# A change to a kernel

A Trainium2 kernel in raw Bass. Each change is traced through the code before it is run; then its result is given, and at the end why.

## The inputs

The reference program's inputs, by name, type and shape:

~~~text
x: float32 [8, 256, 256]
ctx_1024: float32 [8, 77, 256]
L0_attn_Wq: float32 [256, 16, 64]
L0_attn_Wkv_down: float32 [256, 64]
L0_attn_Wk_up: float32 [64, 16, 64]
L0_attn_Wv_up: float32 [64, 16, 64]
L0_attn_Wout: float32 [16, 64, 256]
L0_xattn_q_w: float32 [256, 256]
L0_xattn_q_b: float32 [256]
L0_xattn_kv_w: float32 [512, 256]
L0_xattn_kv_b: float32 [512]
L0_xattn_qn_w: float32 [16]
L0_xattn_qn_b: float32 [16]
L0_xattn_kn_w: float32 [16]
L0_xattn_kn_b: float32 [16]
L0_xattn_out_w: float32 [256, 256]
L0_xattn_out_b: float32 [256]
L0_ffn_gate_w: float32 [8, 256]
L0_ffn_w_gate: float32 [8, 1024, 256]
L0_ffn_w_up: float32 [8, 1024, 256]
L0_ffn_w_down: float32 [8, 256, 1024]
L1_attn_wq: float32 [256, 1024]
L1_attn_wk: float32 [256, 1024]
L1_attn_wv: float32 [256, 1024]
L1_attn_wo: float32 [1024, 256]
L1_attn_rel_emb: float32 [32, 16]
L1_xattn_Wq: float32 [256, 256]
L1_xattn_Wkv: float32 [512, 256]
L1_xattn_Wout: float32 [256, 256]
L1_xattn_bout: float32 [256]
L1_ffn_norm1_w: float32 [256]
L1_ffn_norm2_w: float32 [256]
L1_ffn_wq: float32 [256, 256]
L1_ffn_wk: float32 [256, 256]
L1_ffn_wv: float32 [256, 256]
L1_ffn_wo: float32 [256, 256]
L1_ffn_router_w: float32 [256, 8]
L1_ffn_sh_gate: float32 [256, 512]
L1_ffn_sh_up: float32 [256, 512]
L1_ffn_sh_down: float32 [512, 256]
L1_ffn_e_gate: float32 [8, 256, 512]
L1_ffn_e_up: float32 [8, 256, 512]
L1_ffn_e_down: float32 [8, 512, 256]
~~~

## The kernel

This version passes the check below. Parts that the changes do not touch are left out, as marked.

~~~python
from contextlib import ExitStack
import concourse.bass as bass
from concourse import mybir
F32 = mybir.dt.float32
F32R = mybir.dt.float32r
BF16 = mybir.dt.bfloat16
I32 = mybir.dt.int32
U32 = mybir.dt.uint32
ALU = mybir.AluOpType
ACT = mybir.ActivationFunctionType
AX_X = mybir.AxisListType.X
P = 128
B = 8
S = 256
D = 256
H = 16
TT = S // P
KD = D // P
# ... lines 19 to 43 left out
        self.eng, self.sem, self.before, self.n = eng, sem, before, 0
# ... lines 45 to 52 left out
def make_constants(nc, ctx):
    ident = ctx.enter_context(nc.sbuf_tensor("ident", [P, P], F32))
# ... lines 55 to 58 left out
    sums = nc.dram_tensor("moe_sums", [B * S + P, D], F32).ap()
# ... lines 60 to 79 left out
def context_stage(nc, name, kind, consts, x_in, x_out, w):
    ident = consts[0]
    HD = 16
    rope = kind == "rope"
    NST = 4
    N = B * NST
    RX = 6
    NF = 3
# ... lines 88 to 93 left out
    with ExitStack() as ctx:
        def sb(n, shape, dt=F32):
            return ctx.enter_context(nc.sbuf_tensor(f"{name}_{n}", shape, dt))
        sem = Semaphores(nc, name)
        ctx.callback(sem.close)
        xb = sb("xb", [P, RX, TT, D])
        xT = sb("xT", [P, 2, KD, S], F32R)
        cb = sb("cb", [P, CT, D])
        cT = sb("cT", [P, 2, KD, KB + 2], F32R)
        raw = sb("raw", [P, KD, 3 * D])
        raw_o = sb("raw_o", [P, KD, D])
        wv = sb("wv", [P, 2, KD, D], F32R)
        wo = sb("wo", [P, 2, KD, D], F32R)
        qs = sb("qs", [P, 2, NST, S])
        keys = sb("keys", [P, NST, KB])
        vs = sb("vs", [P, B, H // 2, 4, HD])
# ... lines 110 to 114 left out
        oT = sb("oT", [P, 2, KD, S], F32R)
# ... lines 116 to 125 left out
            wq = sb("wq", [P, 2, KD, D], F32R)
# ... lines 127 to 151 left out
        psS = ctx.enter_context(nc.psum_tensor(f"{name}_psS", [P, 2, 512], F32))
        psK = ctx.enter_context(nc.psum_tensor(f"{name}_psK", [P, 2, 512], F32))
        psO = ctx.enter_context(nc.psum_tensor(f"{name}_psO", [P, 512], F32))
        psF = ctx.enter_context(nc.psum_tensor(f"{name}_psF", [P, NF, 512], F32))
        c_in, kv_in, q_in, o_in, small_in, rows_in = (sem(k + "_in") for k in ("c", "kv", "q", "o", "small", "rows"))
        w_centred, w_high, w_ready = sem("w_centred"), sem("w_high"), sem("w_ready")
# ... lines 158 to 160 left out
        item_ready, item_high = sem("item_ready"), sem("item_high")
        item_taken = [sem(f"item_taken{n}") for n in range(NF)]
# ... lines 163 to 205 left out
        ORDER = list(FRONT) + [(("top",), 0)]
# ... lines 207 to 212 left out
        NUMBER = {key: n for n, key in enumerate(ORDER)}
# ... lines 214 to 220 left out
        def bank(what, b):
            return psF[:, NUMBER[what, b] % NF, :]
# ... lines 223 to 253 left out
            def load_x(b):
                sp.dma_start(xb[:, b % RX, :, :], x_in[b, :, :, :]).then_inc(x_in_sem[b % RX], 16)
# ... lines 256 to 368 left out
            def terms(out, pairs, begun=False):
                n = 3 * len(pairs)
                for j, (l, r) in enumerate(pairs):
                    for k, (a, c) in enumerate(((0, 0), (0, 1), (1, 0))):
                        last = pe.matmul(out, l(a), r(c), start=(not begun and j + k == 0), stop=(3 * j + k == n - 1))
                return last
# ... lines 375 to 748 left out
            def take(what, b):
                ps, sm = bank(what, b), gone(what, b)
                if what[0] == "xT":
                    dve.wait_ge(item_high, HIGHS[what, b] + 1)
                    dve.tensor_tensor(xT[:, 1, :, :].rearrange("p c s -> p (c s)"), ps[:],
                                      xT[:, 0, :, :].rearrange("p c s -> p (c s)"), ALU.subtract).then_inc(sm, 1)
                elif what[0] == "cT":
                    n = sum(rows_of(i) for i in range(2 * what[1], min(2 * what[1] + 2, CT)))
                    at = slice(what[1] * S, what[1] * S + n)
                    dve.wait_ge(item_high, HIGHS[what, b] + 1)
                    dve.tensor_tensor(cT[:, 1, :, at], ps.rearrange("p (c k) -> p c k", c=KD)[:, :, 0:n], cT[:, 0, :, at],
                                      ALU.subtract).then_inc(sm, 1)
                elif what[0] == "out":
                    t = what[1]
                    dve.wait_ge(item_ready, ready(what, b))
                    dve.wait_ge(res_ready, b + 1)
                    if b:
                        dve.wait_ge(x_ready, b)
                    dve.tensor_tensor(y[:, t, :], ps[:, 0:D], res[:, b % 2, t, :], ALU.add).then_inc(sm, 1)
# ... lines 768 to 908 left out
def narrow_stage(nc, name, kind, consts, x_in, x_out, w, extra_out=None):
    ident = consts[0]
# ... lines 911 to 913 left out
    KP = CTX if ctxed else P
    KT = 1 if ctxed else TT
    KEYS = KP * KT
    KE = KEYS + KEYS % 2
    QK = S + KEYS
    NST = 4
    N = B * NST
    RX = 6 if rope else 5
    RV = 3
    NF = 3 if ctxed else 1
    with ExitStack() as ctx:
        def sb(n, shape, dt=F32):
            return ctx.enter_context(nc.sbuf_tensor(f"{name}_{n}", shape, dt))
        sem = Semaphores(nc, name)
        ctx.callback(sem.close)
        xb = sb("xb", [P, RX, TT, D])
        xT = sb("xT", [P, 2, KD, S], F32R)
        raw = sb("raw", [P, KD, 3 * D])
        raw_o = sb("raw_o", [P, KD, D])
        wv = sb("wv", [P, 2, KD, D], F32R)
        wo = sb("wo", [P, 2, KD, D], F32R)
        qk = sb("qk", [P, 2, NST, QK])
        vs = sb("vs", [P, RV, KT, H // 2, 4, HD])
# ... lines 937 to 941 left out
        oT = sb("oT", [P, 2, KD, S], F32R)
# ... lines 943 to 954 left out
            wq = sb("wq", [P, 2, KD, D], F32R)
# ... lines 956 to 989 left out
        psS = ctx.enter_context(nc.psum_tensor(f"{name}_psS", [P, 2 if ctxed else 4, 512], F32))
        psK = ctx.enter_context(nc.psum_tensor(f"{name}_psK", [P, 2, 512], F32))
        psO = ctx.enter_context(nc.psum_tensor(f"{name}_psO", [P, 512], F32))
        psF = ctx.enter_context(nc.psum_tensor(f"{name}_psF", [P, NF, 512], F32))
        w_in, w_scaled, w_high, w_ready = sem("w_in"), sem("w_scaled"), sem("w_high"), sem("w_ready")
# ... lines 995 to 997 left out
        item_ready, item_high = sem("item_ready"), sem("item_high")
        item_taken = [sem(f"item_taken{n}") for n in range(NF)]
# ... lines 1000 to 1020 left out
        elif ctxed:
            FRONT = (("xT",), ("cT",), ("qk", 0), ("qk", 1), ("v",), ("qk", 2), ("qk", 3))
# ... lines 1023 to 1025 left out
        else:
            FRONT = (("xT",), ("qk", 0), ("qk", 1), ("v",), ("qk", 2), ("qk", 3))
# ... lines 1028 to 1033 left out
        ORDER = [(f, 0) for f in FRONT] + [(f, 1) for f in EARLY] + [(("top",), 0)]
# ... lines 1035 to 1040 left out
        NUMBER = {key: n for n, key in enumerate(ORDER)}
# ... lines 1042 to 1047 left out
        def bank(what, b):
            return psF[:, NUMBER[what, b] % NF, :]
# ... lines 1050 to 1052 left out
        def _(sp):
            def load_x(b):
                sp.dma_start(xb[:, b % RX, :, :], x_in[b, :, :, :]).then_inc(x_in_sem[b % RX], 16)
# ... lines 1056 to 1201 left out
        def _(pe):
            def terms(out, pairs, begun=False):
                n = 3 * len(pairs)
                for j, (l, r) in enumerate(pairs):
                    for k, (a, c) in enumerate(((0, 0), (0, 1), (1, 0))):
                        last = pe.matmul(out, l(a), r(c), start=(not begun and j + k == 0), stop=(3 * j + k == n - 1))
                return last
            def item(what, b):
# ... lines 1210 to 1219 left out
                if what[0] == "xT":
# ... lines 1221 to 1224 left out
                    src = xs[:] if rms else xb[:, b % RX, :, :]
# ... lines 1226 to 1234 left out
                elif what[0] == "qk":
# ... lines 1236 to 1239 left out
                    src = cT if ctxed else xT
# ... lines 1241 to 1272 left out
                elif what[0] == "v":
                    pe.wait_ge(w_ready, 3)
                    src = cT if ctxed else xT
# ... lines 1276 to 1384 left out
        def _(act):
# ... lines 1386 to 1391 left out
            for c in range(KD):
                for j in range(2):
                    if rope:
                        for o in range(2):
                            ins = act.activation((wq, wk)[j][:, 0, c, o * P:(o + 1) * P].rearrange("p (r j d) -> p j r d", r=2, j=4),
# ... lines 1397 to 1405 left out
            def take(what, b):
                ps, sm = bank(what, b), gone(what, b)
                act.wait_ge(item_ready, ready(what, b))
                if what[0] == "xT":
                    act.activation(xT[:, 0, :, :].rearrange("p c s -> p (c s)"), ps[:], ACT.Copy).then_inc(item_high, 1)
                elif what[0] == "cT":
                    if b == 0:
                        act.wait_ge(c_zeroed, 1)
                    act.activation(cT[:, 0, :, 0:CTX], ps[:, 0:KD * CTX].rearrange("p (c k) -> p c k", c=KD), ACT.Copy)\
                        .then_inc(item_high, 1)
                elif what[0] == "qk":
                    if (what[1], b) == (0, 0):
                        act.wait_ge(rows_set, 5)
                    act.activation(qk[:, b % 2, what[1], :], ps[:, 0:QK], ACT.Identity, bias=row16[:, 0:1]).then_inc(sm, 1)
                elif what[0] == "q":
                    if b:
                        act.wait_ge(q_normed, b)
                    act.activation(qc[:].rearrange("p t h d -> p (t h d)"), ps[:], ACT.Copy).then_inc(sm, 1)
                elif what[0] == "kv":
                    if b:
                        act.wait_ge(k_normed, b)
                    act.activation(kc[0:KP, :, :].rearrange("p h d -> p (h d)"), ps[0:KP, 0:D], ACT.Copy)
                    act.activation(vs[0:KP, b % RV, 0, :, 0:4:3, :],
                                   ps[0:KP, D:2 * D].rearrange("p (h r d) -> p h r d", r=2, d=HD), ACT.Copy).then_inc(sm, 1)
                elif what[0] == "kT":
                    act.activation(qk[:, b % 2, :, S:QK], ps[:, 0:NST * KEYS].rearrange("p (n k) -> p n k", n=NST), ACT.Copy)\
                        .then_inc(sm, 1)
                elif what[0] == "qT":
                    act.activation(qk[:, b % 2, 2 * what[1]:2 * what[1] + 2, 0:S], ps[:].rearrange("p (r q) -> p r q", r=2),
                                   ACT.Copy).then_inc(sm, 1)
                elif what[0] == "v":
                    for t in range(KT):
                        ins = act.activation(vs[0:KP, b % RV, t, :, 0:4:3, :],
                                             ps[0:KP, t * D:(t + 1) * D].rearrange("p (h r d) -> p h r d", r=2, d=HD), ACT.Copy)
                    ins.then_inc(sm, 1)
# ... lines 1441 to 1448 left out
            def scale_x(b):
# ... lines 1450 to 1452 left out
                for t in range(TT):
                    ins = act.activation(xs[:, t, :], xb[:, b % RX, t, :], ACT.Copy, scale=frstd[:, t:t + 1])
# ... lines 1455 to 1479 left out
        def _(dve):
# ... lines 1481 to 1538 left out
            for c in range(KD):
                for j in range(2):
                    if rope:
                        n += 1
                        dve.wait_ge(w_high, n)
                        dst = (wq, wk)[j][:, :, c, :].rearrange("p z (o r j d) -> p z o j r d", o=2, r=2, j=4)
                        src = raw[:, c, j * D:(j + 1) * D].rearrange("p (o j r d) -> p o j r d", o=2, j=4, r=2)
                        for o in range(2):
                            last = dve.tensor_tensor(dst[:, 1, o, :, :, :], src[:, o, :, :, :], dst[:, 0, o, :, :, :], ALU.subtract)
                    for r in range(0 if rope else 2):
                        n += 1
                        dve.wait_ge(w_high, n)
                        dst = wqk[:, :, c, j, :, :, 0:HD].rearrange("p z (o r) j d -> p z o r j d", r=2)[:, :, :, r, :, :]
                        src = raw[:, c, j * D:(j + 1) * D].rearrange("p (o j r d) -> p o j r d", o=2, j=4, r=2)[:, :, :, r, :]
# ... lines 1553 to 1561 left out
            def take(what, b):
                ps, sm = bank(what, b), gone(what, b)
                if what[0] == "xT":
                    dve.wait_ge(item_high, HIGHS[what, b] + 1)
                    dve.tensor_tensor(xT[:, 1, :, :].rearrange("p c s -> p (c s)"), ps[:],
                                      xT[:, 0, :, :].rearrange("p c s -> p (c s)"), ALU.subtract).then_inc(sm, 1)
                elif what[0] == "cT":
                    dve.wait_ge(item_high, HIGHS[what, b] + 1)
                    dve.tensor_tensor(cT[:, 1, :, 0:CTX], ps[:, 0:KD * CTX].rearrange("p (c k) -> p c k", c=KD),
                                      cT[:, 0, :, 0:CTX], ALU.subtract).then_inc(sm, 1)
                elif what[0] == "out":
                    dve.wait_ge(item_ready, ready(what, b))
                    if ctxed:
                        dve.wait_ge(res_ready, b + 1)
                    elif b:
                        dve.wait_ge(x_stored, 32 * b)
                    r = res[:, b % 2, :, :] if ctxed else xb[:, b % RX, :, :]
                    dve.tensor_tensor(y[:].rearrange("p t d -> p (t d)"), ps[:], r.rearrange("p t d -> p (t d)"), ALU.add)\
                        .then_inc(sm, 1)
            def row_max(n, pair):
                dve.wait_ge(s_ready[pair], n + 1)
                if n >= 2:
                    dve.wait_ge(item_ready, ready(("top",), n - 2))
# ... lines 1585 to 1589 left out
            def shift(n):
                b, st = divmod(n, NST)
                dve.wait_ge(item_ready, ready(("top",), n))
                q = qk[:, b % 2, st, 0:S]
                dve.tensor_tensor(q, bank(("top",), n)[:, 0:S], q, ALU.add).then_inc(q_shifted, 1)
            def out_norm(o):
                dve.wait_ge(r_ready, 2 * o + 2)
                dve.reciprocal(rinv[:, o % 2, :], psO[:, S:2 * S]).then_inc(r_inverse, 1)
# ... lines 1598 to 1600 left out
                dve.tensor_tensor(oN[:, o % 2, :], psO[:, 0:S], rinv[:, o % 2, :], ALU.mult).then_inc(o_norm, 1)
# ... lines 1602 to 1639 left out
            def scale_heads(b):
# ... lines 1641 to 1647 left out
                if b:
                    dve.wait_ge(item_ready, ready(("kT",), b - 1))
# ... lines 1650 to 1693 left out
def wide_stage(nc, name, kind, consts, x_in, x_out, w):
    ident, ident_bf, mask_bf = consts[:3]
    latent = kind == "latent"
    HD = 64
    NP = H // 2
# ... lines 1699 to 1703 left out
    RX = 4
    RP = 3
    with ExitStack() as ctx:
        def sb(n, shape, dt=F32):
            return ctx.enter_context(nc.sbuf_tensor(f"{name}_{n}", shape, dt))
        sem = Semaphores(nc, name)
        ctx.callback(sem.close)
        xb = sb("xb", [P, RX, TT, D])
        xT = sb("xT", [P, 2, KD, S], F32R)
# ... lines 1713 to 1717 left out
        oT = sb("oT", [P, 2, NP, S], F32R)
        wo = sb("wo", [P, 2, NP, D], F32R)
# ... lines 1720 to 1726 left out
        if latent:
            later = sb("later", [P, 2 * P])
            raw_q = sb("raw_q", [P, KD, H * HD])
            raw_k = sb("raw_k", [64, H * HD])
            raw_v = sb("raw_v", [64, H * HD])
            raw_o = sb("raw_o", [P, NP, D])
            raw_d = sb("raw_d", [P, KD, 64])
            wqT = sb("wqT", [P, NP, D])
            bk = sb("bk", [P, NP, P])
            bv = sb("bv", [P, NP, P])
            wq = sb("wq", [P, 2, KD, NP, P], F32R)
            wd = sb("wd", [P, 2, KD, P], F32R)
            qT = sb("qT", [P, 2, NP, S])
            latT = sb("latT", [P, 2, S])
            lat = sb("lat", [P, 2, TT, 64])
        else:
            stage = sb("stage", [P, 2, NP, 2, S])
            raw = {k: stage[:, n // 2, 4 * (n % 2):4 * (n % 2) + 4, :, :].rearrange("p a b c -> p (a b c)")
                   for n, k in enumerate("qkvo")}
            qk = stage
            wqkv = {k: sb("w" + k, [P, 2, KD, H * HD], F32R) for k in "qkv"}
            vs = sb("vs", [P, 2, TT, H * HD])
            onehot = probs[0:32, 0, 0, :]
            emb = probs[0:32, 0, 1, 0:H]
# ... lines 1751 to 1754 left out
            homes = [ap.rearrange("p (h k) -> p h k", k=3 * P) for ap in
                     (vs[:, 0, :, :].rearrange("p t d -> p (t d)")[:, 0:15 * P], bias_up[:].rearrange("p h k -> p (h k)"),
                      vs[:, 1, :, :].rearrange("p t d -> p (t d)")[:, 0:15 * P],
                      pT[:].rearrange("p a b c -> p (a b c)")[:, 0:6 * P])]
            loads, upside_down = [], []
            for home in homes:
                loads.append((len(upside_down), home))
                upside_down += [home[:, n, :] for n in range(home.shape[1])]
            load_of = [max(n for n, (first, _) in enumerate(loads) if first <= h) for h in range(H)]
        psS = ctx.enter_context(nc.psum_tensor(f"{name}_psS", [P, 4, 512], F32))
# ... lines 1765 to 1771 stand in the diff
        diag_out = sem("diag_out")
        small_in, raw_in, lowered = sem("small_in"), [sem(f"raw_in_{k}") for k in "qkvo"], [sem(f"lowered_{k}") for k in "qkvo"]
        bias_in, bias_made = [sem(f"bias_in{n}") for n in range(4)], sem("bias_made")
        item_ready, item_high, item_taken = sem("item_ready"), sem("item_high"), sem("item_taken")
        s_ready, s_max, p_exp = sem("s_ready"), sem("s_max"), sem("p_exp")
# ... lines 1777 to 1783 left out
        if latent:
            FRONT = (("xT",), ("latT",), ("q", 0), ("lat",), ("q", 1), ("q", 2), ("q", 3))
            PLAN = {(0, 1): ("xT",), (1, 0): ("latT",), (1, 1): ("out",), (2, 0): ("lat",), (3, 0): ("q", 0),
                    (4, 0): ("q", 1), (5, 0): ("q", 2), (6, 0): ("q", 3)}
        else:
            FRONT = (("xT",), ("qk", 0), ("qk", 1), ("qk", 2), ("v", 0, 0), ("v", 1, 0), ("qk", 3), ("qk", 4),
                     ("qk", 5), ("qk", 6), ("qk", 7), ("v", 0, 1), ("v", 1, 1))
            PLAN = {(0, 1): ("xT",), (1, 0): ("qk", 0), (1, 1): ("out",), (2, 1): ("qk", 1),
                    (3, 0): ("qk", 2), (3, 1): ("v", 0, 0), (4, 0): ("v", 1, 0), (4, 1): ("qk", 3), (5, 0): ("qk", 4),
                    (5, 1): ("qk", 5), (6, 0): ("qk", 6), (6, 1): ("qk", 7), (7, 0): ("v", 0, 1), (7, 1): ("v", 1, 1)}
        ORDER = [(f, 0) for f in FRONT]
# ... lines 1795 to 1797 left out
                at = b - 1 if what[0] == "out" else b + 1
                if 0 <= at < B:
                    SLOTS[b, p, half] = len(ORDER)
                    ORDER.append((what, at))
# ... lines 1802 to 1822 stand in the diff
                    src = w["w" + k].rearrange("(c p) k -> p c k", p=P)
                    sp.dma_start(raw[k].rearrange("p (c k) -> p c k", c=src.shape[1]), src).then_inc(raw_in[n], 16)
                    if k == "k":
                        sp.wait_ge(pre_taken, 1)
                        sp.dma_start(w["diag"], diag).then_inc(diag_out, 16)
                sp.wait_ge(diag_out, 16)
                for n, (first, home) in enumerate(loads):
                    sp.dma_start(home, bass.AP(tensor=w["diag"].tensor, offset=first * 512,
                                               ap=[[1, P], [512, home.shape[1]], [1, 3 * P]])).then_inc(bias_in[n], 16)
            for b in range(1, RX - 1):
                load_x(b)
# ... lines 1834 to 1840 left out
        def _(pool):
            pool.memset(minus_half[:], -0.5).then_inc(halves, 1)
            if latent:
                pool.memset(bk[:], 0.0).then_inc(pre_zeroed, 1)
                pool.memset(bv[:], 0.0).then_inc(pre_zeroed, 1)
# ... lines 1846 to 1849 left out
            else:
# ... lines 1851 to 1854 left out
                for n, k in ((2, "v"), (3, "o")):
                    dst = wo if k == "o" else wqkv[k]
                    pool.wait_ge(pre_high, n + 1)
                    pool.tensor_tensor(dst[:, 1, :, :].rearrange("p a b -> p (a b)"), raw[k],
                                       dst[:, 0, :, :].rearrange("p a b -> p (a b)"), ALU.subtract).then_inc(lowered[n], 1)
            pool.wait_ge(halves, 3 if latent else 2)
# ... lines 1861 to 1875 left out
            for g in range(G):
                if g + 1 < G:
                    normalize(g + 1)
                if g % NP == 3 and g >= NP:
                    root(g // NP - 1)
            root(B - 1)
        @block.tensor
        def _(pe):
            def terms(out, pairs, start=True, stop=True):
                n = 3 * len(pairs)
                for j, (l, r) in enumerate(pairs):
# ... lines 1887 to 1922 stand in the diff
                for h in range(H):
                    pe.wait_ge(bias_in[load_of[h]], 16)
                    if h >= 2:
# ... lines 1926 to 1953 stand in the diff
                    pe.wait_ge(lowered[0], 1)
# ... lines 1955 to 1967 stand in the diff
                    pe.wait_ge(o_taken, (b + 1) * NP)
                    if latent:
                        pe.wait_ge(w_ready, 9)
# ... lines 1971 to 1977 stand in the diff
                b, p = divmod(g, NP)
                slot = 2 * (g % 2)
                if latent:
                    pe.wait_ge(item_taken, max(taken(("q", p // 2), b), taken(("latT",), b)))
                else:
                    pe.wait_ge(item_taken, taken(("qk", p), b))
                if g >= 2:
                    pe.wait_ge(s_max, g - 1)
                for t in range(TT):
                    rows = slice(t * P, (t + 1) * P)
                    for j in range(2):
                        r = slice(64 * j, 64 * j + 64)
                        if latent:
                            last = pe.matmul(psS[:, slot + j, P * t:P * t + KEYS[t]], qT[r, b % 2, p, rows],
                                             latT[r, b % 2, 0:KEYS[t]], start=True, stop=True)
                        else:
                            last = pe.matmul(psS[:, slot + j, t * S:(t + 1) * S], qk[r, b % 2, p, 0, rows],
# ... lines 1995 to 2008 left out
            def values(g):
                b, p = divmod(g, NP)
# ... lines 2011 to 2013 left out
                pe.wait_ge(item_taken, taken(("lat",), b) if latent else
                           max(taken(("v", 0, p // 4), b), taken(("v", 1, p // 4), b)))
                for k in range(TT):
                    q0 = P * k if latent else 0
                    for j in range(2):
                        v = lat[:, b % 2, k, :] if latent else vs[:, b % 2, k, (2 * p + j) * HD:(2 * p + j + 1) * HD]
# ... lines 2020 to 2026 stand in the diff
            scores(0)
            scores(1)
            for g in range(G):
                b, p = divmod(g, NP)
                if g + 2 < G:
                    scores(g + 2)
                if (b, p, 0) in SLOTS:
                    item(*ORDER[SLOTS[b, p, 0]])
                turn(g)
                if (b, p, 1) in SLOTS:
                    item(*ORDER[SLOTS[b, p, 1]])
                if g:
                    values(g - 1)
            values(G - 1)
            item(("out",), B - 1)
        @block.scalar
# ... lines 2043 to 2052 stand in the diff
                                   psS[:, quarter, :], ACT.Copy).then_inc(pre_taken, 1)
                act.wait_ge(pre_zeroed, 2)
                for n, (dst, scale) in enumerate(((bk, 0.125), (bv, 1.0))):
                    act.wait_ge(pre_ready, 5 + n)
                    for j in range(2):
# ... lines 2058 to 2063 stand in the diff
                    split(wq[:, 0, c, p0:p0 + 4, :].rearrange("p a k -> p (a k)"), psS[:, quarter, :])
                for quarter in range(4):
                    act.wait_ge(pre_ready, 11 + quarter)
                    split(wo[:, 0, 2 * quarter:2 * quarter + 2, :].rearrange("p a d -> p (a d)"), psS[:, quarter, :])
            else:
                act.wait_ge(pre_ready, 1)
                act.activation(diag, psT[0:H, 0, :], ACT.Copy).then_inc(pre_taken, 1)
# ... lines 2071 to 2094 stand in the diff
                if g >= RP:
                    act.wait_ge(t_ready, g - RP + 1)
                for j in range(2):
                    for t in range(TT):
                        at = slice(SEG[t], SEG[t] + KEYS[t])
                        ins = act.activation(probs[:, r, j, at], sbias[:, g % 2, j, at], ACT.Exp,
                                             bias=nmx[:, r, j, t:t + 1], scale=-1.0,
                                             accum_out=sums[:, r, j, t:t + 1])
                ins.then_inc(p_exp, 1)
            def take_out(g):
                act.wait_ge(o_ready, g + 1)
# ... lines 2106 to 2112 stand in the diff
            for g in range(G):
                b, p = divmod(g, NP)
                if g >= 2:
                    take_out(g - 2)
                for half in range(2):
                    if (b, p, half) in SLOTS:
                        what, at = ORDER[SLOTS[b, p, half]]
                        if what[0] != "out":
                            take(what, at)
                    if half == 0 and g + 2 < G:
                        exponential(g + 2)
            take_out(G - 2)
# ... lines 2125 to 2151 stand in the diff
                    dve.tensor_copy(bias[:, h, :], psT[:, h % 2, 0:3 * P]).then_inc(bias_made, 1)
            def row_max(g):
                r, slot = g % RP, 2 * (g % 2)
                dve.wait_ge(s_ready, g + 1)
                if g >= 2:
                    dve.wait_ge(p_exp, g - 1)
                for j in range(2):
                    for t in range(TT):
                        a = (TT - 1 - t) * P
                        at = slice(SEG[t], SEG[t] + KEYS[t])
                        added = later[:, a:2 * P] if latent else bias[:, 2 * (g % NP) + j, a:a + S]
# ... lines 2163 to 2171 left out
            def copy_turned(g):
# ... lines 2173 to 2175 left out
                dve.tensor_copy(pT[:, g % 2, :, :].rearrange("p j (k r c) -> p r (j k) c", r=2, c=64),
                                psT[:, :, 0:PW].rearrange("p r (n c) -> p r n c", c=64)).then_inc(t_taken, 1)
            def out_low(g):
                dve.wait_ge(o_high, g + 1)
                dve.tensor_tensor(oT[:, 1, g % NP, :], psO[:, 0:S], oT[:, 0, g % NP, :], ALU.subtract).then_inc(o_taken, 1)
            def take(what, b):
                if what[0] == "xT":
                    dve.wait_ge(item_high, HIGHS[what, b] + 1)
                    dve.tensor_tensor(xT[:, 1, :, :].rearrange("p c s -> p (c s)"), psF[:],
                                      xT[:, 0, :, :].rearrange("p c s -> p (c s)"), ALU.subtract).then_inc(item_taken, 1)
                elif what[0] == "out":
                    dve.wait_ge(item_ready, taken(what, b))
                    dve.tensor_tensor(y[:].rearrange("p t d -> p (t d)"), psF[:],
                                      xb[:, b % RX, :, :].rearrange("p t d -> p (t d)"), ALU.add).then_inc(item_taken, 1)
            step = Chain(dve, ln_step, 0)
            def spread(b):
                dve.wait_ge(item_taken, taken(("out",), b))
# ... lines 2193 to 2199 left out
            def finish(b):
                dve.wait_ge(rs_done, b + 1)
                if b:
                    dve.wait_ge(x_stored, 16 * b)
                for t in range(TT):
# ... lines 2205 to 2212 stand in the diff
                dve.wait_ge(halves, 3)
            row_max(0)
            row_max(1)
            inverse(0)
            for g in range(G):
                b, p = divmod(g, NP)
# ... lines 2219 to 2238 left out
def expert_choice_stage(nc, consts, x_in, x_out, a):
    ident = consts[0]
    E, I = 8, 1024
# ... lines 2242 to 2244 left out
    IC = I // P
    BE = B * E
    GR = NT // ST
    sums = nc.dram_tensor("ec_sums", [B * S, D], F32).ap()
    x_rows = x_in.rearrange("b p t d -> b t p d").rearrange("b t p d -> (b t p) d")
    with ExitStack() as ctx:
        def sb(n, shape, dt=F32):
            return ctx.enter_context(nc.sbuf_tensor(f"ec_{n}", shape, dt))
        sem = Semaphores(nc, "ec")
# ... lines 2254 to 2257 left out
        xT = sb("xT", [P, 4, KD, S])
# ... lines 2259 to 2273 left out
        wd = sb("wd", [P, 2, IC, D])
# ... lines 2275 to 2287 left out
        psX = ctx.enter_context(nc.psum_tensor("ec_psX", [P, 2, 512], F32))
# ... lines 2289 to 2311 left out
        def bank(b):
            return (psX, psA)[b % 2][:, b // 2 % 2, :]
        def logit_bank(b):
            return (psG, psU)[b % 2][:, b // 2 % 2, 0:TT * E]
        with nc.Block() as block:
            @block.sync
            def _(sp):
# ... lines 2319 to 2321 left out
                def load_down(e):
                    sp.dma_start(wd[:, e % 2, :, :], wd_d[e, :, :, :]).then_inc(down_loaded[e % 2], 16)
# ... lines 2324 to 2600 left out
def moe_stage(nc, consts, x_in, base_in, x_out, a):
    ident, blank, rows, sums = consts[0], consts[3], consts[4], consts[5]
    E, F, K = 8, 512, 2
    FC = F // P
    KT = K * NT
    NR = rows.shape[0] // P
    NG = NT + NR
    RX, RY = 6, 3
    GR = 4
    with ExitStack() as ctx:
        def sb(n, shape, dt=F32):
            return ctx.enter_context(nc.sbuf_tensor(f"moe_{n}", shape, dt))
        sem = Semaphores(nc, "moe")
# ... lines 2614 to 2617 left out
        with nc.sbuf_tensor("moe_xT", [P, NT, KD, P], F32) as xT:
# ... lines 2619 to 2662 left out
        psX = ctx.enter_context(nc.psum_tensor("moe_psX", [P, 512], F32))
# ... lines 2664 to 2684 left out
        def bank(b):
            return (psG, psU)[b % 2][:, b // 2 % 2, :] if b < 4 else psH[:] if b == 5 else psX[:]
        with nc.Block() as block:
# ... lines 2688 to 2888 left out
            def _(act):
# ... lines 2890 to 2905 left out
                def high_x(g):
                    if g >= 2:
                        act.wait_ge(up_ready, g - 1)
                    if g < NT:
                        src = xT[:, g, :, :].rearrange("p c s -> p (c s)")
                    else:
                        act.wait_ge(xg_turned, g - NT + 1)
                        src = psX[:, 0:D]
# ... lines 2914 to 3100 left out
    elif kind in ("rope", "cross"):
# ... lines 3102 to 3144 left out
    onehot = (np.arange(32)[:, None] == bucket[None, :]).astype(np.float32)
# ... lines 3146 to 3171 left out
~~~

## The check

Each version is built for the chip and then run in the instruction-level simulator with its race detector on. The run must end, and the outputs must be finite and agree with the reference within bounds. A version can fail by a data race, a semaphore race, a deadlock, NaN or inf, wrong values, a read of memory that it has not written, or a refusal by the build. The simulator fills memory that was never written with NaN and refuses most reads of bytes that still belong to an earlier tile.

## Change 1, to the kernel above

~~~diff
--- before.py
+++ after.py
@@ -1765,7 +1765,7 @@
         psT = ctx.enter_context(nc.psum_tensor(f"{name}_psT", [P, 2, 512], F32))
         psO = ctx.enter_context(nc.psum_tensor(f"{name}_psO", [P, 512], F32))
         psF = ctx.enter_context(nc.psum_tensor(f"{name}_psF", [P, 512], F32))
-        w_in = sem("w_in")
+        q_in, k_in, v_in, d_in, o_in = (sem(k + "_in") for k in "qkvdo")
         x_in_sem = [sem(f"x_in{n}") for n in range(RX)]
         pre_ready, pre_taken, pre_zeroed, pre_high = sem("pre_ready"), sem("pre_taken"), sem("pre_zeroed"), sem("pre_high")
         w_ready = sem("w_ready")
@@ -1802,21 +1802,26 @@
         ORDER.append((("out",), B - 1))
         NUMBER = {key: n for n, key in enumerate(ORDER)}
         HIGHS = {key: n for n, key in enumerate(k for k in ORDER if k[0][0] == "xT")}
+        FRONT_HOMES = {("q", 0): psT[:, 0, :], ("lat",): psO[:], ("q", 1): psT[:, 1, :], ("q", 3): psO[:]} if latent else {}
+        HELD = {("q", 2): ("latT",), ("q", 3): ("lat",)}
         def taken(what, b):
             return NUMBER[what, b] + 1
+        def bank(what, b):
+            return FRONT_HOMES.get(what, psF[:]) if b == 0 else psF[:]
         @block.sync
         def _(sp):
             def load_x(b):
                 sp.dma_start(xb[:, b % RX, :, :], x_in[b, :, :, :]).then_inc(x_in_sem[b % RX], 16)
-            load_x(0)
             if latent:
-                sp.dma_start(raw_d[:], w["Wkv_down"].rearrange("(c p) k -> p c k", p=P)).then_inc(w_in, 16)
-                sp.dma_start(raw_q[:], w["Wq"].rearrange("(c p) h k -> p c (h k)", p=P)).then_inc(w_in, 16)
-                sp.dma_start(raw_k[:], w["Wk_up"].rearrange("c h k -> c (h k)")).then_inc(w_in, 16)
-                sp.dma_start(raw_v[:], w["Wv_up"].rearrange("c h k -> c (h k)")).then_inc(w_in, 16)
+                sp.dma_start(raw_q[:], w["Wq"].rearrange("(c p) h k -> p c (h k)", p=P)).then_inc(q_in, 16)
+                sp.dma_start(raw_k[:], w["Wk_up"].rearrange("c h k -> c (h k)")).then_inc(k_in, 16)
+                sp.dma_start(raw_v[:], w["Wv_up"].rearrange("c h k -> c (h k)")).then_inc(v_in, 16)
+                sp.dma_start(raw_d[:], w["Wkv_down"].rearrange("(c p) k -> p c k", p=P)).then_inc(d_in, 16)
+                load_x(0)
                 sp.dma_start(raw_o[:], w["Wout"].rearrange("h k o -> (h k) o").rearrange("(c p) o -> p c o", p=P))\
-                    .then_inc(w_in, 16)
+                    .then_inc(o_in, 16)
             else:
+                load_x(0)
                 sp.dma_start(emb, w["rel_emb"]).then_inc(small_in, 16)
                 sp.dma_start(onehot, w["onehot"]).then_inc(small_in, 16)
                 for n, k in enumerate("qkvo"):
@@ -1887,36 +1892,6 @@
                     for k, (a, c) in enumerate(((0, 0), (0, 1), (1, 0))):
                         last = pe.matmul(out, l(a), r(c), start=(start and j + k == 0), stop=(stop and 3 * j + k == n - 1))
                 return last
-            pre = 0
-            if latent:
-                pe.wait_ge(w_in, 5 * 16)
-                for quarter in range(4):
-                    for p2 in range(2):
-                        for c in range(KD):
-                            p = 2 * quarter + p2
-                            last = pe.transpose(psS[:, quarter, p2 * D + c * P:p2 * D + (c + 1) * P],
-                                                raw_q[:, c, p * P:(p + 1) * P], ident[:])
-                    last.then_inc(pre_ready, 1)
-                for n, src in enumerate((raw_k, raw_v)):
-                    for p in range(NP):
-                        last = pe.transpose(psT[:, n, p * 64:(p + 1) * 64], src[:, p * P:(p + 1) * P], ident[:64, :64])
-                    last.then_inc(pre_ready, 1)
-                pe.wait_ge(pre_taken, 8)
-                for quarter in range(4):
-                    c, p0 = quarter // 2, 4 * (quarter % 2)
-                    for p in range(p0, p0 + 4):
-                        last = pe.matmul(psS[:, quarter, (p - p0) * P:(p - p0 + 1) * P], wqT[:, p, c * P:(c + 1) * P],
-                                         bk[:, p, :], start=True, stop=True)
-                    last.then_inc(pre_ready, 1)
-                pe.wait_ge(w_ready, 5)
-                for quarter in range(4):
-                    for p in range(2 * quarter, 2 * quarter + 2):
-                        last = pe.matmul(psS[:, quarter, (p % 2) * D:(p % 2 + 1) * D], bv[:, p, :], raw_o[:, p, :],
-                                         start=True, stop=True)
-                    last.then_inc(pre_ready, 1)
-            else:
-                pe.wait_ge(small_in, 2 * 16)
-                pe.matmul(psT[0:H, 0, :], emb, onehot, start=True, stop=True).then_inc(pre_ready, 1)
             def turn_bias():
                 pe.wait_ge(pre_taken, 1)
                 pe.wait_ge(pre_zeroed, 1)
@@ -1926,28 +1901,32 @@
                         pe.wait_ge(bias_made, h - 1)
                     pe.matmul(psT[:, h % 2, 0:3 * P], flip[:], upside_down[h], start=True, stop=True).then_inc(pre_ready, 1)
             def item(what, b):
-                n = NUMBER[what, b]
-                if n:
+                n, ps = NUMBER[what, b], bank(what, b)
+                if latent and b == 0 and what in HELD:
+                    pe.wait_ge(item_taken, taken(HELD[what], 0))
+                elif latent and b == 0 and what in FRONT_HOMES:
+                    pe.wait_ge(item_taken, taken(("latT",) if what == ("lat",) else ("xT",), 0))
+                elif n:
                     pe.wait_ge(item_taken, n)
                 if what[0] == "xT":
                     pe.wait_ge(x_in_sem[b % RX], 16 * (b // RX + 1))
                     for c in range(KD):
                         for t in range(TT):
-                            last = pe.transpose(psF[:, c * S + t * P:c * S + (t + 1) * P],
+                            last = pe.transpose(ps[:, c * S + t * P:c * S + (t + 1) * P],
                                                 xb[:, b % RX, t, c * P:(c + 1) * P], ident[:])
                 elif what[0] == "latT":
                     pe.wait_ge(w_ready, 1)
-                    last = terms(psF[:, 0:S], [(lambda a, c=c: wd[:, a, c, :], lambda a, c=c: xT[:, a, c, :])
+                    last = terms(ps[:, 0:S], [(lambda a, c=c: wd[:, a, c, :], lambda a, c=c: xT[:, a, c, :])
                                                for c in range(KD)])
                 elif what[0] == "lat":
                     for t in range(TT):
-                        last = pe.transpose(psF[:, t * 64:(t + 1) * 64], latT[0:64, b % 2, t * P:(t + 1) * P],
+                        last = pe.transpose(ps[:, t * 64:(t + 1) * 64], latT[0:64, b % 2, t * P:(t + 1) * P],
                                             ident[:64, :64])
                 elif what[0] == "q":
                     pe.wait_ge(w_ready, 5)
                     for j in range(2):
                         p = 2 * what[1] + j
-                        last = terms(psF[:, j * S:(j + 1) * S],
+                        last = terms(ps[:, j * S:(j + 1) * S],
                                      [(lambda a, c=c: wq[:, a, c, p, :], lambda a, c=c: xT[:, a, c, :])
                                       for c in range(KD)])
                 elif what[0] == "qk":
@@ -1955,13 +1934,13 @@
                     pe.wait_ge(lowered[1], 1)
                     for j, k in enumerate("qk"):
                         cols = slice(what[1] * P, (what[1] + 1) * P)
-                        last = terms(psF[:, j * S:(j + 1) * S],
+                        last = terms(ps[:, j * S:(j + 1) * S],
                                      [(lambda a, c=c: wqkv[k][:, a, c, cols], lambda a, c=c: xT[:, a, c, :])
                                       for c in range(KD)])
                 elif what[0] == "v":
                     pe.wait_ge(lowered[2], 1)
                     t, half = what[1:]
-                    last = terms(psF[:], [(lambda a, c=c: xT[:, a, c, t * P:(t + 1) * P],
+                    last = terms(ps, [(lambda a, c=c: xT[:, a, c, t * P:(t + 1) * P],
                                            lambda a, c=c: wqkv["v"][:, a, c, half * 512:half * 512 + 512])
                                           for c in range(KD)])
                 else:
@@ -1971,7 +1950,7 @@
                     else:
                         pe.wait_ge(lowered[3], 1)
                     for t in range(TT):
-                        last = terms(psF[:, t * D:(t + 1) * D], [(lambda a, p=p: oT[:, a, p, t * P:(t + 1) * P],
+                        last = terms(ps[:, t * D:(t + 1) * D], [(lambda a, p=p: oT[:, a, p, t * P:(t + 1) * P],
                                                                   lambda a, p=p: wo[:, a, p, :]) for p in range(NP)])
                 last.then_inc(item_ready, 1)
             def scores(g):
@@ -2020,7 +1999,39 @@
                         last = pe.matmul(psO[64 * j:64 * j + 64, q0:S], v, pT[:, g % 2, j, k * S:k * S + S - q0],
                                          start=(k == 0), stop=(k == TT - 1))
                 last.then_inc(o_ready, 1)
-            for what in FRONT:
+            if latent:
+                pe.wait_ge(q_in, 16)
+                for quarter in range(4):
+                    for p2 in range(2):
+                        for c in range(KD):
+                            p = 2 * quarter + p2
+                            last = pe.transpose(psS[:, quarter, p2 * D + c * P:p2 * D + (c + 1) * P],
+                                                raw_q[:, c, p * P:(p + 1) * P], ident[:])
+                    last.then_inc(pre_ready, 1)
+                for n, src in enumerate((raw_k, raw_v)):
+                    pe.wait_ge((k_in, v_in)[n], 16)
+                    for p in range(NP):
+                        last = pe.transpose(psT[:, n, p * 64:(p + 1) * 64], src[:, p * P:(p + 1) * P], ident[:64, :64])
+                    last.then_inc(pre_ready, 1)
+                item(("xT",), 0)
+                pe.wait_ge(pre_taken, 8)
+                for quarter in range(4):
+                    c, p0 = quarter // 2, 4 * (quarter % 2)
+                    for p in range(p0, p0 + 4):
+                        last = pe.matmul(psS[:, quarter, (p - p0) * P:(p - p0 + 1) * P], wqT[:, p, c * P:(c + 1) * P],
+                                         bk[:, p, :], start=True, stop=True)
+                    last.then_inc(pre_ready, 1)
+                pe.wait_ge(o_in, 16)
+                pe.wait_ge(w_ready, 5)
+                for quarter in range(4):
+                    for p in range(2 * quarter, 2 * quarter + 2):
+                        last = pe.matmul(psS[:, quarter, (p % 2) * D:(p % 2 + 1) * D], bv[:, p, :], raw_o[:, p, :],
+                                         start=True, stop=True)
+                    last.then_inc(pre_ready, 1)
+            else:
+                pe.wait_ge(small_in, 2 * 16)
+                pe.matmul(psT[0:H, 0, :], emb, onehot, start=True, stop=True).then_inc(pre_ready, 1)
+            for what in FRONT[1:] if latent else FRONT:
                 if not latent and what == ("v", 0, 0):
                     turn_bias()
                 item(what, 0)
@@ -2043,10 +2054,26 @@
         def _(act):
             def split(dst, src, scale=1.0):
                 act.activation(dst, src, ACT.Copy, scale=scale).then_inc(pre_high, 1)
+            def take(what, b):
+                ps = bank(what, b)
+                act.wait_ge(item_ready, taken(what, b))
+                if what[0] == "xT":
+                    act.activation(xT[:, 0, :, :].rearrange("p c s -> p (c s)"), ps, ACT.Copy).then_inc(item_high, 1)
+                    return
+                if what[0] == "latT":
+                    ins = act.activation(latT[:, b % 2, :], ps[:, 0:S], ACT.Copy)
+                elif what[0] == "lat":
+                    ins = act.activation(lat[:, b % 2, :, :].rearrange("p t k -> p (t k)"), ps[:, 0:TT * 64], ACT.Copy)
+                elif what[0] == "q":
+                    ins = act.activation(qT[:, b % 2, 2 * what[1]:2 * what[1] + 2, :].rearrange("p a s -> p (a s)"),
+                                         ps, ACT.Copy)
+                elif what[0] == "qk":
+                    ins = act.activation(qk[:, b % 2, what[1], :, :].rearrange("p a s -> p (a s)"), ps, ACT.Copy)
+                else:
+                    t, half = what[1:]
+                    ins = act.activation(vs[:, b % 2, t, half * 512:half * 512 + 512], ps, ACT.Copy)
+                ins.then_inc(item_taken, 1)
             if latent:
-                act.wait_ge(w_in, 5 * 16)
-                split(wd[:, 0, :, 0:64], raw_d[:])
-                split(wd[:, 0, :, 64:P], raw_d[:])
                 for quarter in range(4):
                     act.wait_ge(pre_ready, quarter + 1)
                     act.activation(wqT[:, 2 * quarter:2 * quarter + 2, :].rearrange("p a d -> p (a d)"),
@@ -2058,6 +2085,10 @@
                         r = slice(64 * j, 64 * j + 64)
                         act.activation(dst[r, :, r], psT[r, n, :].rearrange("p (a k) -> p a k", a=NP), ACT.Copy,
                                        scale=scale).then_inc(pre_taken, 1)
+                take(("xT",), 0)
+                act.wait_ge(d_in, 16)
+                split(wd[:, 0, :, 0:64], raw_d[:])
+                split(wd[:, 0, :, 64:P], raw_d[:])
                 for quarter in range(4):
                     c, p0 = quarter // 2, 4 * (quarter % 2)
                     act.wait_ge(pre_ready, 7 + quarter)
@@ -2071,24 +2102,6 @@
                 for n, k in enumerate("qkvo"):
                     act.wait_ge(raw_in[n], 16)
                     split((wo if k == "o" else wqkv[k])[:, 0, :, :].rearrange("p a b -> p (a b)"), raw[k])
-            def take(what, b):
-                act.wait_ge(item_ready, taken(what, b))
-                if what[0] == "xT":
-                    act.activation(xT[:, 0, :, :].rearrange("p c s -> p (c s)"), psF[:], ACT.Copy).then_inc(item_high, 1)
-                    return
-                if what[0] == "latT":
-                    ins = act.activation(latT[:, b % 2, :], psF[:, 0:S], ACT.Copy)
-                elif what[0] == "lat":
-                    ins = act.activation(lat[:, b % 2, :, :].rearrange("p t k -> p (t k)"), psF[:, 0:TT * 64], ACT.Copy)
-                elif what[0] == "q":
-                    ins = act.activation(qT[:, b % 2, 2 * what[1]:2 * what[1] + 2, :].rearrange("p a s -> p (a s)"),
-                                         psF[:], ACT.Copy)
-                elif what[0] == "qk":
-                    ins = act.activation(qk[:, b % 2, what[1], :, :].rearrange("p a s -> p (a s)"), psF[:], ACT.Copy)
-                else:
-                    t, half = what[1:]
-                    ins = act.activation(vs[:, b % 2, t, half * 512:half * 512 + 512], psF[:], ACT.Copy)
-                ins.then_inc(item_taken, 1)
             def exponential(g):
                 r = g % RP
                 act.wait_ge(s_max, g + 1)
@@ -2106,7 +2119,7 @@
                 if g % NP == 0 and g:
                     act.wait_ge(item_ready, taken(("out",), g // NP - 1))
                 act.activation(oT[:, 0, g % NP, :], psO[:, 0:S], ACT.Copy).then_inc(o_high, 1)
-            for what in FRONT:
+            for what in FRONT[1:] if latent else FRONT:
                 take(what, 0)
             exponential(0)
             exponential(1)
@@ -2125,27 +2138,6 @@
             take_out(G - 1)
         @block.vector
         def _(dve):
-            if latent:
-                for j in range(2):
-                    dve.wait_ge(pre_high, j + 1)
-                    last = dve.tensor_tensor(wd[:, 1, :, 64 * j:64 * j + 64], raw_d[:], wd[:, 0, :, 64 * j:64 * j + 64],
-                                             ALU.subtract)
-                last.then_inc(w_ready, 1)
-                for quarter in range(4):
-                    c, p0 = quarter // 2, 4 * (quarter % 2)
-                    dve.wait_ge(pre_high, 3 + quarter)
-                    dst = wq[:, :, c, p0:p0 + 4, :].rearrange("p z a k -> p z (a k)")
-                    ins = dve.tensor_tensor(dst[:, 1, :], psS[:, quarter, :], dst[:, 0, :], ALU.subtract)
-                    ins.then_inc(w_ready, 1)
-                for quarter in range(4):
-                    dve.wait_ge(pre_high, 7 + quarter)
-                    dst = wo[:, :, 2 * quarter:2 * quarter + 2, :].rearrange("p z a d -> p z (a d)")
-                    dve.tensor_tensor(dst[:, 1, :], psS[:, quarter, :], dst[:, 0, :], ALU.subtract).then_inc(w_ready, 1)
-            else:
-                for n, k in ((0, "q"), (1, "k")):
-                    dve.wait_ge(pre_high, n + 1)
-                    dve.tensor_tensor(wqkv[k][:, 1, :, :].rearrange("p a b -> p (a b)"), raw[k],
-                                      wqkv[k][:, 0, :, :].rearrange("p a b -> p (a b)"), ALU.subtract).then_inc(lowered[n], 1)
             def set_bias():
                 for h in range(H):
                     dve.wait_ge(pre_ready, h + 2)
@@ -2205,8 +2197,30 @@
                     last = dve.tensor_scalar(xn[:, t, :], y[:, t, :], mv[:, t, 0:1], rstd[:, t:t + 1],
                                              ALU.subtract, ALU.mult)
                 last.then_inc(x_ready, 1)
-            take(("xT",), 0)
+            if latent:
+                take(("xT",), 0)
+                for j in range(2):
+                    dve.wait_ge(pre_high, j + 1)
+                    last = dve.tensor_tensor(wd[:, 1, :, 64 * j:64 * j + 64], raw_d[:], wd[:, 0, :, 64 * j:64 * j + 64],
+                                             ALU.subtract)
+                last.then_inc(w_ready, 1)
+                for quarter in range(4):
+                    c, p0 = quarter // 2, 4 * (quarter % 2)
+                    dve.wait_ge(pre_high, 3 + quarter)
+                    dst = wq[:, :, c, p0:p0 + 4, :].rearrange("p z a k -> p z (a k)")
+                    ins = dve.tensor_tensor(dst[:, 1, :], psS[:, quarter, :], dst[:, 0, :], ALU.subtract)
+                    ins.then_inc(w_ready, 1)
+                for quarter in range(4):
+                    dve.wait_ge(pre_high, 7 + quarter)
+                    dst = wo[:, :, 2 * quarter:2 * quarter + 2, :].rearrange("p z a d -> p z (a d)")
+                    dve.tensor_tensor(dst[:, 1, :], psS[:, quarter, :], dst[:, 0, :], ALU.subtract).then_inc(w_ready, 1)
+            else:
+                for n, k in ((0, "q"), (1, "k")):
+                    dve.wait_ge(pre_high, n + 1)
+                    dve.tensor_tensor(wqkv[k][:, 1, :, :].rearrange("p a b -> p (a b)"), raw[k],
+                                      wqkv[k][:, 0, :, :].rearrange("p a b -> p (a b)"), ALU.subtract).then_inc(lowered[n], 1)
             if not latent:
+                take(("xT",), 0)
                 set_bias()
                 dve.wait_ge(bias_made, H)
             else:
~~~

### Trace

1. Hunks, all in `wide_stage`.
- 1765: `w_in` is replaced by `q_in, k_in, v_in, d_in, o_in`.
- 1802: adds `FRONT_HOMES`, `HELD`, `bank`. For latent b = 0, q0 goes to `psT[:,0]`, lat to `psO`, q1 to `psT[:,1]`, q3 to `psO`. Loads are reordered, one semaphore each.
- 1887: the PE preamble is removed from the top.
- 1926, 1955, 1971: `item` writes `ps = bank(...)` and has new `item_taken` waits.
- 2020: the PE preamble is placed later, with `item(("xT",),0)` before `pre_taken` 8, `o_in` added, and `FRONT[1:]` for latent.
- 2043, 2058, 2071: ACT `take` moves up and reads `ps`. `take(xT,0)` and the `wd` splits follow the bk/bv copies. `act.wait_ge(w_in, 80)` goes.
- 2106: ACT runs `FRONT[1:]`.
- 2125, 2205: the DVE preamble moves down, with `take(xT,0)` first for latent and after the `lowered` steps otherwise.

2. DMA semaphores. Each new semaphore has one DMA and is waited at 16: `q_in` before the `raw_q` transposes, `k_in`/`v_in` before theirs, `o_in` before the matmuls reading `raw_o`, `d_in` on ACT before `split(..., raw_d)`. DVE reads `raw_d` after `pre_high` 1, which comes from a split issued behind `d_in`. The Trainium skill, "DMA: Bandwidth & Descriptors", states that the full 16 means all data landed. Pool lines 1846 to 1849 are left out.

3. Latent preamble counts.
- PE `pre_ready`: 1–4 for q transposes, 5–6 for k, v, 7–10 for wq, 11–14 for wo. `item(xT)` increments `item_ready`, so these numbers stand.
- ACT `pre_taken`: 4 + 2·2 = 8, matching `pe.wait_ge(pre_taken, 8)`.
- `pre_high`: 1–2 wd, 3–6 wq, 7–10 wo. DVE waits j+1, 3+quarter, 7+quarter.
- `w_ready`: 1, then 2–5, then 6–9.

Is there a cycle? PE issues xT,0 with no `item_taken` wait (n = 0) before waiting `pre_taken` 8. ACT gives the 8 increments before `take(xT,0)`. DVE's `take(xT,0)` needs `item_high` 1, then ACT's wd and wq splits lead to `w_ready` 5, which frees PE. No wait depends on a later one. In `psF`, ACT reads after `item_ready` 1 and DVE after `item_high` 1.

4. Front items for b = 0. NUMBER: xT 0, latT 1, q0 2, lat 3, q1 4, q2 5, q3 6, so `taken` is 1 to 7.
- latT: `psF`, waits `item_taken` ≥ 1, the DVE read of `psF`, which also completes `xT[:,1]`.
- q0: `psT[:,0]`, waits ≥ 1. The earlier reader of `psT` is the bk copy, covered by PE's `pre_taken` 8.
- lat: `psO`, waits ≥ 2; its input `latT` is written by increment 2.
- q1: `psT[:,1]`, waits ≥ 1; the bv copy is under `pre_taken` 8.
- q2: in `HELD`, `psF`, waits ≥ 2, so ACT has read latT out of `psF`.
- q3: in `HELD` (tested first), `psO`, waits ≥ 4, so ACT has read lat out of `psO`.

5. Bank pairs while PE runs ahead. PE writes `psT` bank 0 while ACT reads `psF`, `psO` while ACT reads `psT` 0, `psT` 1 while ACT reads `psO`, `psF` while ACT reads `psT`, and `psO` while ACT reads `psT` 1 or `psF`. The Trainium skill, "PSUM — Partial Sum Buffer", forbids two engines in one bank × quadrant at once; each of these views is a full 512-column fp32 bank of its own. In q items `terms` opens two groups, j = 0 then j = 1, one after the other. The second `start` clears bits only after the first group's last matmul was issued, and the data stay.

6. Can different increments meet an `item_taken` wait? Increment 1 comes from DVE, and 2 to 7 come from ACT. ACT's first needs `item_ready` 2, which PE gives only after waiting `item_taken` 1. So DVE's is first, and ACT's follow its FIFO queue. ACT's `item_ready` waits are met by PE matmuls, which complete in program order. The next item is (xT,1), n = 7, at slot (0,0,1). It waits ≥ 7 before writing `psF` and before `xT` is overwritten; all q matmuls reading `xT` are complete by then. DVE's increment 8 follows that chain, leaving the count unambiguous.

7. First reuse of `psT`. The q0 and q1 results are read by ACT as increments 3 and 5. The next writer of `psT` is `turn(0)`, whose body is left out. PE order from the printed loop: `scores(0)`, `scores(1)`, then at g = 0 `scores(2)`, then `turn(0)`.
- `scores(0)`: p = 0, max(taken(q0) = 3, taken(latT) = 2) = 3.
- `scores(1)`: p = 1, also 3.
- `scores(2)`: p = 2, p//2 = 1, taken(q1) = 5.

Does `turn(0)` overwrite `psT[:,1]` under ACT's q1 read? `scores(2)` stands before it on PE and waits `item_taken` ≥ 5, which covers both reads. In addition, `exponential(0)` follows all seven takes on ACT's queue.

8. First reuse of `psO`. ACT reads q3 from `psO` as increment 7. The next writer is `values(0)`, issued at g = 1, whose own printed wait is only taken(lat) = 4. Is 7 reached earlier? At g = 0, PLAN (0,1) gives `item(xT,1)`, with `elif n: pe.wait_ge(item_taken, n)` at n = 7, ahead of `values(0)` in PE order. That line closes it. `values` uses `start=(k == 0)`, so bits left by q3 are cleared per quadrant pair written.

9. `psS` reuse. `scores(0)` writes `psS` slots 0 and 1, last read by ACT's wo splits and DVE's wo subtractions (`w_ready` 6–9). No printed PE line waits `w_ready` 9 before `scores(0)`; the printed one is in the out item. In the old order DVE's `take(xT,0)` came after those subtractions, so `item_taken` 1 implied them. That order is now reversed: `take(xT,0)` is first on DVE. So `item_taken` 1 covers nothing of the wo reads.

Does another chain cover them? `scores(0)` waits `item_taken` ≥ 3, ACT's q0 take, which follows ACT's wo splits in queue order. That covers ACT's reads only. DVE's subtraction for quarter 0 waits `pre_high` 7 and reads `psS[:,0]`. PE's waits since then are `w_ready` 1 and 5 and `item_taken` ≤ 4, none produced by DVE after those subtractions. All printed opening waits of `scores(0)` and `scores(1)` are on `item_taken`; `s_max` applies only from g = 2. PE's write to `psS[:,0..3]` is therefore unordered against DVE's four reads. This is a write-after-read race and a bank conflict.

10. Non-latent path. `bank` returns `psF` always. PE order is the emb matmul, then FRONT. DVE order is lowered q, k, `take(xT,0)`, `set_bias`, as before. Later trips (b ≥ 1) use `psF` with the old wait n, through to (out, 7).

11. Weighing. Steps 2 to 8 close. Step 9 leaves PE's `scores(0)` and `scores(1)` writes to `psS` without any semaphore path from DVE's wo subtractions, on every schedule, though timing would usually hide it. Forecast: the race detector reports a data race on `psS` in the latent stage.

Verdict before the run: it fails with a data race (chance of passing: 10 in 100).

### Result

The version failed with a data race.

~~~text
PsumBankConflict: PSUM bank conflict (core 0): PE WRITE(L0a_psS) and the earlier DVE READ(L0a_psS) both use PSUM bank 0, partitions 0-31, and nothing orders them: the earlier instruction is DVE instruction #8 and engine PE is only synchronized with DVE instructions through #7.
Prior Instruction I-3802 : DVE TensorTensor wait:S[L0a_pre_high]>=7 out=[dt.float32r@L0a_wo_set+2048:[[4096, 128], [1, 512]]] in=[dt.float32@L0a_psS_set:[[2048, 128], [1, 512]], dt.float32r@L0a_wo_set:[[4096, 128], [1, 512]]] op=AluOpType.subtract  update:S[L0a_w_ready]++1
Current Instruction I-479 :  PE Matmult wait:S[L0a_item_taken]>=3 out=[dt.float32@L0a_psS_set:[[2048, 128], [1, 128]]] in=[dt.float32@L0a_latT_set:[[512, 64], [1, 128]], dt.float32@L0a_qT_set:[[4096, 64], [1, 128]]] start_tensor_calc=True stop_tensor_calc=True tile_size=(64, 128) tile_position=(0, 0) 
~~~

## Trying a fix

Step 9 found this. Prior I-3802 is DVE's `wo` subtraction for quarter 0, waiting `L0a_pre_high` >= 7; current I-479 is the first matmul of `scores(0)`, behind `L0a_item_taken` >= 3. Counting `take` as #1, `w_ready` 5 covers #7, not #8. A repair can supply `w_ready` 9 before `scores(0)`.

~~~diff
--- before.py
+++ after.py
@@ -2036,4 +2036,6 @@
                     turn_bias()
                 item(what, 0)
+            if latent:
+                pe.wait_ge(w_ready, 9)
             scores(0)
             scores(1)
~~~

The ninth `w_ready` increment follows all four `wo` subtractions in DVE's queue, so both `scores(0)` and `scores(1)` come after every preamble read of `psS`. No cycle arises: those subtractions need `pre_high` 10 and so `pre_ready` 14, which PE gives before the front items. The early moves stay. The remaining risk is a second fault hidden behind this one, perhaps at `turn(0)` or in Pool's left-out lines; steps 7 and 8 close the printed reuses of `psT` and `psO`. Chance of passing: 90 in 100.

The patched version passed the check.

The run confirms that PE's one wait on `w_ready` 9 closes the race in the simulator; the patched version was not run on a chip. It cures the fault and keeps the early moves. For `scores(0)`, which writes slots 0 and 1, `w_ready` 7 would do, so some possible overlap with the last two `wo` subtractions is given up. The out item's own wait on 9 is now redundant in the latent path. The try's "before the front items" is true only from latT on: PE issues `item(("xT",), 0)` before `pre_ready` 14. No cycle follows, for that item waits only for its load.

## Why change 1 failed

The rule comes from the Trainium skill, "PSUM — Partial Sum Buffer": two engines must not use one bank × quadrant at once, reads included. In the kernel before the change `take(("xT",), 0)` stood after the `wo` subtractions on DVE, so the latT item's `pe.wait_ge(item_taken, n)` at n = 1 covered them. On a chip an overlap would raise `PSUM_COLLISION` or corrupt `wo[:, 1]`; whether the timing overlaps there was not run.

The trace in hindsight. Step 9 decided it and holds: it named the lost ordering through `item_taken` 1, PE's last DVE wait on the preamble at `w_ready` 5, and the quarter 0 read of `psS`. Step 8's "only taken(lat) = 4" rested on left-out lines of `values`, and step 7 on the left-out body of `turn`; both closed on printed waits. Step 11's "timing would usually hide it" was a guess, not run. The patched version keeps Pool, `turn` and `values` unchanged, so those doubts close for the simulator. The unordered writes to slots 1–3 are the same fault, covered by the same wait.

To carry over. When an incrementing instruction moves earlier in its engine's stream, list the accesses it used to follow. For each, find a wait that still holds the next conflicting access of another engine behind it; in PSUM any access to the same bank × quadrant conflicts, reads included.
